# A change to a kernel

A Trainium2 kernel in Tile for eight cores. Each change is traced through the code before it is run; then its result is given, and at the end why.

## The inputs

From the reference program:

~~~python
kernel_name = 'mk_seq_postln_d1_jaxref_r4_49c945'
_drawn_inputs = setup_float32
def setup_float32(seed: int=0):
    np.random.seed(seed)
    _w = jnp.asarray
    def _L0_attn_setup():
        import jax, jax.numpy as jnp
        import numpy as np
        DIM_MODEL = 512
        DQK = 64
        DV = 64
        NUM_HEADS = 32
        NUM_GROUPS = 8
        H_PER_G = NUM_HEADS // NUM_GROUPS
        ROPE_THETA = 10000.0
        RMS_EPS = 1e-06
        def _rope(x):
            d = x.shape[-1]
            s = x.shape[-2]
            inv_freq = 1.0 / ROPE_THETA ** (jnp.arange(0, d, 2, dtype=jnp.float32) / d)
            ang = jnp.arange(s, dtype=jnp.float32)[:, None] * inv_freq[None, :]
            cos, sin = (jnp.cos(ang), jnp.sin(ang))
            x1, x2 = (x[..., :d // 2], x[..., d // 2:])
            return jnp.concatenate([x1 * cos - x2 * sin, x2 * cos + x1 * sin], axis=-1)
        key = jax.random.key(0)
        k1, k2, k3 = jax.random.split(key, 3)
        b, s = (2, 512)
        concat = NUM_HEADS * DQK + NUM_GROUPS * (DQK + DV)
        x = jax.random.normal(k1, (b, s, DIM_MODEL), dtype=jnp.float32)
        w_in = jax.random.normal(k2, (concat, DIM_MODEL), dtype=jnp.float32) * DIM_MODEL ** (-0.5)
        w_out = jax.random.normal(k3, (DIM_MODEL, NUM_HEADS * DV), dtype=jnp.float32) * (NUM_HEADS * DV) ** (-0.5)
        rms_w = jnp.ones((DIM_MODEL,), dtype=jnp.float32)
        return {'x': x, 'w_in': w_in, 'w_out': w_out, 'rms_w': rms_w}
    _L0_attn_in = _L0_attn_setup()
    def _L0_ffn_setup():
        import jax, jax.numpy as jnp
        import numpy as np
        def ternary_quantize(t, threshold, scale):
            return jnp.where(t > threshold, scale, jnp.where(t < -threshold, -scale, 0.0)).astype(t.dtype)
        key = jax.random.key(0)
        k1, k2, k3 = jax.random.split(key, 3)
        B, S, D = (4, 1024, 512)
        x = jax.random.normal(k1, (B, S, D), dtype=jnp.float32)
        weight = jax.random.normal(k2, (D, D), dtype=jnp.float32) * 0.02
        rram_variation = jax.random.normal(k3, (D, D), dtype=jnp.float32) * 0.05
        return {'x': x, 'weight': weight, 'rram_variation': rram_variation}
    _L0_ffn_in = _L0_ffn_setup()
    _d = {'L0_attn_x': _L0_attn_in['x'], 'L0_attn_w_in': _L0_attn_in['w_in'], 'L0_attn_w_out': _L0_attn_in['w_out'], 'L0_attn_rms_w': _L0_attn_in['rms_w'], 'L0_ffn_weight': _L0_ffn_in['weight'], 'L0_ffn_rram_variation': _L0_ffn_in['rram_variation']}
    _x0 = _d['L0_attn_x']
    _d['L0_attn_x'] = jax.random.normal(jax.random.fold_in(jax.random.key(0), 1), (2, 1024, 512), dtype=_x0.dtype)
    del _x0
    return _d
def setup_float32(seed=0):
    import zlib
    import numpy as np
    out = dict(_drawn_inputs(seed))
    spreads = {'L0_attn_rms_w': (1.0, 0.2)}
    factors = {}
    for name, (base, spread) in spreads.items():
        noise = np.random.default_rng([zlib.crc32(name.encode()), seed]).standard_normal(out[name].shape)
        drawn = base * np.exp(spread * noise) if base else spread * noise
        out[name] = jnp.asarray(drawn.astype(out[name].dtype))
    for name, factor in factors.items():
        out[name] = (out[name] * factor).astype(out[name].dtype)
    return out
def setup_inputs():
    return {k: jnp.asarray(v).astype(jnp.bfloat16) for k, v in setup_float32(0).items()}
~~~

## The kernel

This version passes the check below.

~~~python
import numpy as np
import ml_dtypes
from concourse import mybir, bass
from concourse.libnrt import (PhysicalAddress, get_dma_mask_from_physical, logical_to_physical_core_id)
ET = mybir.EngineType
T0 = (0, 512, 768, 896)
NT = (4, 2, 1, 1)
NS = (1, 2, 4, 4)
SAFE = 1e18
AF = mybir.ActivationFunctionType
OP = mybir.AluOpType
BF = mybir.dt.bfloat16
F32 = mybir.dt.float32
bf16 = ml_dtypes.bfloat16
def input_shard_spec():
    return {
        "L0_attn_x": ("core_a", None, None),
        "L0_attn_w_out": (None, ("core_b", "hbm")),
    }
def _peer(arm, r):
    lg = arm.logical - arm.logical % 8 + r
    ph = logical_to_physical_core_id(lg, arm.node_id_4, trn_type="TRN2")
    pa = PhysicalAddress.from_phys(ph, node_id=arm.node_id_4)
    return pa, get_dma_mask_from_physical(int(arm) % 128, ph)
def _pick(mask, lo, n):
    e = [k for k in range(16) if mask >> k & 1]
    return sum(1 << k for k in e[lo:lo + n])
def _tables():
    d, s = 64, 1024
    inv = 1.0 / 10000.0 ** (np.arange(0, d, 2, dtype=np.float32) / d)
    ang = np.arange(s, dtype=np.float32)[:, None] * inv[None, :].astype(np.float32)
    cos, sin = np.cos(ang).T, np.sin(ang).T
    c = np.concatenate([cos] * 4, 0)
    sn = np.concatenate([-sin, sin, -sin, sin], 0)
    ident = np.eye(128, dtype=np.float32)
    rot = np.zeros((128, 128), np.float32)
    for m in range(128):
        rot[m ^ 32, m] = 1.0
    half = (np.arange(128)[:, None] // 64 == np.arange(128)[None, :] // 64).astype(np.float32)
    pair = np.concatenate([(np.arange(128)[:, None] % r == np.arange(128)[None, :] % r) * (r / 128) for r in (64, 32)], 1)
    return c.astype(bf16), sn.astype(bf16), np.concatenate([ident, rot, 2 * ident, half], 1).astype(bf16), pair.astype(np.float32)
def kernel(tc, ins, outs):
    nc = tc.nc
    x, w_in, w_out = ins["L0_attn_x"], ins["L0_attn_w_in"], ins["L0_attn_w_out"]
    rms_w, fw, fv = ins["L0_attn_rms_w"], ins["L0_ffn_weight"], ins["L0_ffn_rram_variation"]
    out = outs[0]
    tcos, tsin, tmat, tpair = _tables()
    dcos = nc.inline_tensor(tcos, name="tcos")
    dsin = nc.inline_tensor(tsin, name="tsin")
    dmat = nc.inline_tensor(tmat, name="tmat")
    dpair = nc.inline_tensor(tpair, name="tpair")
    def mm(o, l, r, start, stop):
        nc.tensor.matmul(o, lhsT=l, rhs=r, start=start, stop=stop, skip_group_check=True)
    with (
        tc.tile_pool(name="const", bufs=1) as cp,
        tc.tile_pool(name="work", bufs=2) as wp,
        tc.tile_pool(name="psS", bufs=2, space=bass.MemoryType.PSUM) as psS,
        tc.tile_pool(name="psO", bufs=2, space=bass.MemoryType.PSUM) as psO,
        tc.tile_pool(name="psM", bufs=2, space=bass.MemoryType.PSUM) as psM,
        tc.manual_schedule(engines={ET.PE, ET.Activation, ET.SP, ET.Pool, ET.DVE}),
    ):
        xT = cp.tile([128, 4, 1024], BF, name="xT")
        wraw = cp.tile([128, 4, 768], BF, name="wraw")
        rw = cp.tile([128, 4], BF, name="rw")
        mats = cp.tile([128, 512], BF, name="mats")
        ident, rotm, ident2, half = (mats[:, i * 128:(i + 1) * 128] for i in range(4))
        cosT = cp.tile([128, 1024], BF, name="cosT")
        sinT = cp.tile([128, 1024], BF, name="sinT")
        x0 = cp.tile([128, 2, 512], BF, name="x0")
        nc.scalar.dma_start(out=mats[:], in_=dmat[:, :])
        nc.scalar.dma_start(out=x0[:], in_=x[0, 0:256, :].rearrange("(j p) m -> p j m", p=128))
        sq4 = nc.sync.partition_id() % 4
        nc.sync.dma_start_transpose(out=wraw[:, :, 512:640], in_=w_in[bass.ds(sq4 * 128 + 2048, 128), :])
        nc.sync.dma_start_transpose(out=wraw[:, :, 0:512], in_=w_in[bass.ds(sq4 * 512, 512), :])
        nc.sync.dma_start_transpose(out=wraw[:, :, 640:768], in_=w_in[bass.ds(sq4 * 128 + 2560, 128), :])
        nc.scalar.dma_start(out=rw[:], in_=rms_w[:].rearrange("(k p) -> p k", p=128))
        nc.scalar.dma_start(out=cosT[:, 0:256], in_=dcos[:, 0:256])
        nc.scalar.dma_start(out=sinT[:, 0:256], in_=dsin[:, 0:256])
        nc.scalar.preload_act_table_set("natural_log_exp_and_others")
        for b in range(1, 4):
            nc.sync.dma_start_transpose(out=xT[:, :, b * 256:(b + 1) * 256], in_=x[0, b * 256:(b + 1) * 256, :])
        nc.sync.dma_start(out=cosT[:, 256:1024], in_=dcos[:, 256:1024])
        nc.sync.dma_start(out=sinT[:, 256:1024], in_=dsin[:, 256:1024])
        woT = cp.tile([128, 4, 512], BF, name="woT")
        fT = cp.tile([128, 4, 512], BF, name="fT")
        vT = cp.tile([128, 4, 512], BF, name="vT")
        nc.sync.dma_start_transpose(out=woT[:], in_=w_out[:, :])
        nc.sync.dma_start_transpose(out=fT[:], in_=fw[:, :])
        nc.sync.dma_start_transpose(out=vT[:], in_=fv[:, :])
        pair = cp.tile([128, 256], F32, name="pair")
        xres = [cp.tile([128, 512 // NS[e]], BF, name=f"xres{e}") for e in range(4)]
        def load_res():
            nc.sync.dma_start(out=pair[:], in_=dpair[:, :])
            nc.sync.dma_start(out=xres[0][:], in_=x[0, bass.ds(sq4 * 128, 128), :])
            for e in range(1, 4):
                n, w = 128 // NS[e], 512 // NS[e]
                for o in range(NS[e]):
                    nc.sync.dma_start(out=xres[e][n * o:n * o + n, :],
                                      in_=x[0, bass.ds(sq4 * n + T0[e], n), o * w:(o + 1) * w])
        eps6 = cp.tile([128, 1], F32, name="eps6")
        nc.vector.memset(eps6[:], 1e-6)
        eps5 = cp.tile([128, 1], F32, name="eps5")
        nc.vector.memset(eps5[:], 1e-5)
        ln33 = cp.tile([128, 1], F32, name="ln33")
        nc.vector.memset(ln33[:], float(np.log(0.33)))
        ones = cp.tile([128, 128], BF, name="ones")
        nc.vector.memset(ones[:], 1.0)
        zeros = cp.tile([128, 512], BF, name="zeros")
        nc.vector.memset(zeros[:], 0.0)
        v1 = cp.tile([128, 8, 2, 65], BF, name="v1")
        nc.vector.memset(v1[:, :, :, 64:65], 1.0)
        rcv = [cp.tile([128, 4, 512 // NS[e]], BF, name=f"rcv{e}") for e in range(4)]
        g = [cp.tile([128, 2 * NT[e], 512], BF, name=f"g{e}") for e in range(4)]
        wT = cp.tile([128, 6, 4, 128], BF, name="wT")
        qk = cp.tile([128, 5, 1024], BF, name="qk")
        ob = cp.tile([128, 8, 512], BF, name="ob")
        oT = cp.tile([128, 4, 1024], BF, name="oT")
        wfT = cp.tile([128, 4, 512], BF, name="wfT")
        rb, cs, s4s, qss, qrs = {}, {}, {}, {}, {}
        def clear(e):
            nc.gpsimd.memset(g[e][:], 0.0)
        def scale_w(f):
            if f in (0, 5):
                o, i = wT[:, f], wraw[:, :, 512 + 128 * (f // 5):640 + 128 * (f // 5)]
                (nc.gpsimd if f == 5 else nc.vector).tensor_tensor(
                    out=o, in0=i, in1=rw[:].unsqueeze(2).to_broadcast([128, 4, 128]), op=OP.mult)
            else:
                (nc.gpsimd if f == 4 else nc.vector).tensor_tensor(out=wT[:, f].rearrange("p k (g d) -> p k g d", g=2),
                                        in0=wraw[:, :, 0:512].rearrange("p k (g h d) -> p h k g d", g=2, h=4)[:, f - 1],
                                        in1=rw[:].unsqueeze(2).unsqueeze(3).to_broadcast([128, 4, 2, 64]), op=OP.mult)
        def prep0(b):
            bs = slice(b * 256, (b + 1) * 256)
            sq = wp.tile([128, 4, 256], BF, name="sq")
            if b == 0:
                pt = psM.tile([128, 4, 256], BF, name="ptx", tag="M")
                for j in range(2):
                    for k in range(4):
                        nc.tensor.transpose(pt[:, k, j * 128:(j + 1) * 128], x0[:, j, k * 128:(k + 1) * 128], ident)
                nc.vector.tensor_copy(out=xT[:, :, bs], in_=pt[:])
                nc.scalar.activation(out=sq[:], in_=pt[:], func=AF.Square)
                s4s[b] = sq
                return
            nc.scalar.activation(out=sq[:], in_=xT[:, :, bs], func=AF.Square)
            s2 = wp.tile([128, 2, 256], BF, name="s2")
            nc.vector.tensor_tensor(out=s2[:], in0=sq[:, 0:2, :], in1=sq[:, 2:4, :], op=OP.add)
            s4 = wp.tile([128, 1, 256], BF, name="s4")
            nc.vector.tensor_tensor(out=s4[:], in0=s2[:, 0:1, :], in1=s2[:, 1:2, :], op=OP.add)
            s4s[b] = s4
        def prep1(b):
            bs = slice(b * 256, (b + 1) * 256)
            s4 = s4s.pop(b)
            nk = s4.shape[1]
            ps = psM.tile([128, 258], F32, name="pss", tag="M")
            for k in range(nk):
                mm(ps[:, 0:256], ones[:], s4[:, k, :], k == 0, k == nk - 1)
            for j in range(2):
                for k in range(nk):
                    mm(ps[:, 256 + j:257 + j], s4[:, k, j * 128:(j + 1) * 128], ones[:, 0:1], k == 0, k == nk - 1)
            lr = wp.tile([128, 258], F32, name="lr")
            nc.scalar.activation(out=lr[:], in_=ps[:], func=AF.Ln, scale=1.0 / 512, bias=eps6[:])
            r = cp.tile([128, 258], F32, name=f"rb{b}")
            nc.scalar.activation(out=r[:], in_=lr[:], func=AF.Exp, scale=-0.5)
            c = cp.tile([128, 2, 256], BF, name=f"cs{b}")
            eng = nc.gpsimd if b else nc.vector
            eng.tensor_tensor(out=c[:, 0, :], in0=cosT[:, bs], in1=r[:, 0:256], op=OP.mult)
            eng.tensor_tensor(out=c[:, 1, :], in0=sinT[:, bs], in1=r[:, 0:256], op=OP.mult)
            rb[b], cs[b] = r, c
        early = {}
        def proj(b, f0, n, part=None):
            bs = slice(b * 256, (b + 1) * 256)
            ps = early.pop(b, None)
            done = int(ps is not None)
            if not done:
                ps = psM.tile([128, 512], F32, name="ps", tag="M")
            for j in range(done, part or n):
                for k in range(4):
                    mm(ps[:, j * 256:(j + 1) * 256], wT[:, f0 + j, k, :], xT[:, k, bs], k == 0, k == 3)
            if part:
                early[b] = ps
                return
            if n == 1:
                for j in range(2):
                    for k in range(4):
                        mm(ps[:, 256 + j * 128:384 + j * 128], xT[:, k, b * 256 + j * 128:b * 256 + (j + 1) * 128],
                           wT[:, 5, k, :], k == 0, k == 3)
            if b not in qss:
                qss[b] = wp.tile([128, 5, 256], BF, name="qs")
            nc.scalar.copy(out=qss[b][:, f0:f0 + n, :], in_=ps[:, 0:n * 256].rearrange("p (j t) -> p j t", j=n))
            if n == 1:
                for j in range(2):
                    nc.vector.tensor_scalar(out=v1[:, 2 * b + j, :, 0:64],
                                            in0=ps[:, 256 + j * 128:384 + j * 128].rearrange("p (g d) -> p g d", g=2),
                                            scalar1=rb[b][:, 256 + j:257 + j], scalar2=None, op0=OP.mult)
        def rotate(b):
            qrs[b] = wp.tile([128, 5, 256], BF, name="qr")
            for i in range(4):
                nc.sync.dma_start(out=qrs[b][32 * i:32 * i + 32], in_=qss[b][32 * (i ^ 1):32 * (i ^ 1) + 32])
        def rope(b, f0, n):
            bs = slice(b * 256, (b + 1) * 256)
            qs = qss[b][:, f0:f0 + n, :]
            if b in qrs:
                pr = qrs[b][:, f0:f0 + n, :]
            else:
                pt = psM.tile([128, 512], F32, name="pr", tag="M")
                mm(pt[:, 0:n * 256], rotm, qs.rearrange("p j t -> p (j t)"), True, True)
                pr = pt[:, 0:n * 256].rearrange("p (j t) -> p j t", j=n)
            c = cs[b]
            cb = c[:, 0, :].unsqueeze(1).to_broadcast([128, n, 256])
            sb = c[:, 1, :].unsqueeze(1).to_broadcast([128, n, 256])
            t1 = wp.tile([128, 5, 256], BF, name="t1")
            nc.vector.tensor_tensor(out=t1[:, 0:n], in0=qs, in1=cb, op=OP.mult)
            t2 = wp.tile([128, 5, 256], BF, name="t2")
            nc.vector.tensor_tensor(out=t2[:, 0:n], in0=pr, in1=sb, op=OP.mult)
            nc.vector.tensor_tensor(out=qk[:, f0:f0 + n, bs], in0=t1[:, 0:n], in1=t2[:, 0:n], op=OP.add)
        fu = {}
        def ffn_weights(i):
            a, step = divmod(i, 5)
            f, o = fT[:, a, :], wfT[:, a, :]
            if step == 0:
                fu[a] = [wp.tile([128, 512], BF, name=n) for n in ("ft", "fu")]
            t, u = fu[a]
            if step == 0:
                nc.vector.tensor_scalar(out=t[:], in0=f, scalar1=0.2, scalar2=None, op0=OP.is_gt)
            elif step == 1:
                nc.vector.tensor_scalar(out=u[:], in0=f, scalar1=-0.2, scalar2=None, op0=OP.is_lt)
            elif step == 2:
                nc.vector.tensor_tensor(out=u[:], in0=u[:], in1=t[:], op=OP.subtract)
            elif step == 3:
                nc.vector.tensor_scalar(out=t[:], in0=vT[:, a, :], scalar1=-1 / 0.6, scalar2=None, op0=OP.mult)
            else:
                nc.vector.tensor_tensor(out=o, in0=u[:], in1=t[:], op=OP.add)
        chunks = ((0, 2), (2, 2), (4, 2), (6, 1), (7, 1))
        its = []
        for c, (b0, nb) in enumerate(chunks):
            for h in range(4):
                if nb == 2:
                    its += [(c, h, (b0, b0 + 1), i == 0, i == c) for i, b0 in enumerate([2 * c] + list(range(0, 2 * c, 2)))]
                else:
                    n0 = b0 - 4
                    its += [(c, h, (b0,) + tuple(range(n0)), True, False), (c, h, tuple(range(n0, b0)), False, True)]
        P, po = {}, {}
        rls = cp.tile([128, 8, 4, 2], F32, name="rls")
        def qk_it(n):
            c, h, kbs, diag, last = its[n]
            b0, nb = chunks[c]
            s = psS.tile([128, 2, 512], F32, name="s", tag="S")
            m = 0
            for j, kb in enumerate(kbs):
                q0 = 128 if kb == b0 + 1 else 0
                w = nb * 128 - q0
                for gg in range(2):
                    sl = slice(64 * gg, 64 * gg + 64)
                    mm(s[:, gg, m:m + w], qk[sl, 0, kb * 128:(kb + 1) * 128],
                       qk[sl, 1 + h, b0 * 128 + q0:(b0 + nb) * 128], True, True)
                m += w
            p = wp.tile([128, 2, 512], BF, name="p", bufs=5)
            nc.scalar.activation(out=p[:, :, 0:m], in_=s[:, :, 0:m], func=AF.Exp, scale=0.125)
            if diag:
                if nb == 2:
                    pd = p[:].rearrange("p g (s q) -> p g s q", s=2)[:, :, :, 0:128]
                    pat = [[0, 2], [0, 2], [1, 128]]
                else:
                    pd, pat = p[:, :, 0:128], [[0, 2], [1, 128]]
                nc.gpsimd.affine_select(out=pd, in_=pd, pattern=pat, base=0,
                                        channel_multiplier=-1, compare_op=OP.is_ge, fill=0.0)
            P[n] = p
        def pv_it(n):
            c, h, kbs, diag, last = its[n]
            b0, nb = chunks[c]
            if diag:
                po[c, h] = psO.tile([128, 2, 2, 65], F32, name="po")
            p = P.pop(n)
            first = diag
            m = 0
            for kb in kbs:
                skip = kb == b0 + 1
                for gg in range(2):
                    for qb in range(skip, nb):
                        col = m + (qb - skip) * 128
                        mm(po[c, h][:, gg, qb, :], p[:, gg, col:col + 128], v1[:, kb, gg, :], first, last)
                        first = False
                m += (nb - skip) * 128
            if last:
                o = po.pop((c, h))
                rl = rls[:, b0:b0 + nb, h, :].rearrange("p q (g o) -> p g q o", o=1)
                nc.vector.reciprocal(out=rl, in_=o[:, :, 0:nb, 64:65])
                nc.vector.tensor_tensor(
                    out=ob[:, b0:b0 + nb, :].rearrange("p q (g h d) -> p g q h d", g=2, h=4)[:, :, :, h, :],
                    in0=o[:, :, 0:nb, 0:64], in1=rl.to_broadcast([128, 2, nb, 64]), op=OP.mult)
        cnt = cp.tile([128, 4], mybir.dt.int32, name="cnt")
        parts = ((0, 4), (4, 6), (6, 7), (7, 8))
        def check(i):
            a, b = parts[i]
            v = rls[:, a:b].rearrange("p t h g -> p (t h g)")
            ok = wp.tile([128, 32], F32, name="ok")[:, 0:8 * (b - a)]
            nc.vector.tensor_scalar(out=ok, in0=v, scalar1=SAFE, scalar2=None, op0=OP.is_le)
            nc.vector.scalar_tensor_tensor(out=ok, in0=v, scalar=1 / SAFE, in1=ok, op0=OP.is_ge, op1=OP.mult)
            safe = wp.tile([128, 1], BF, name="safe")
            nc.vector.tensor_reduce(out=safe[:], in_=ok, axis=mybir.AxisListType.X, op=OP.min)
            go["safe"] = safe
        def vote(i):
            n = (psS if i == 3 else psM).tile([128, 1], F32, name="n", tag="S" if i == 3 else "M")
            mm(n[:], ones[:], go["safe"][:], True, True)
            nc.vector.tensor_copy(out=cnt[:, i:i + 1], in_=n[:])
        def fence(i):
            ta, tb = parts[i]
            rv = nc.values_load(cnt[0:1, i:i + 1], min_val=0, max_val=128)
            with tc.If(rv < 128, preferred_fallthrough_block=False):
                mask = wraw[:].rearrange("p a b -> p (a b)")[:, 0:1920]
                nc.vector.memset(mask, 0.0)
                nc.gpsimd.affine_select(out=mask, in_=mask, pattern=[[-1, 1920]], base=896, channel_multiplier=1,
                                        compare_op=OP.is_ge, fill=-3e38)
                kz = xT[:, 0:2, :]
                nc.vector.memset(kz, 0.0)
                for gg in range(2):
                    sl = slice(64 * gg, 64 * gg + 64)
                    nc.vector.tensor_copy(out=kz[sl, gg, :], in_=qk[sl, 0, :])
                with tc.For_i(ta, tb, 1) as t:
                    with tc.For_i(0, 4, 1) as h:
                        for gg in range(2):
                            s = psS.tile([128, 1024], F32, name="s", tag="S")
                            for k0 in (0, 512):
                                mm(s[:, k0:k0 + 512], qk[:, bass.ds(h + 1, 1), bass.ds(t * 128, 128)], kz[:, gg, k0:k0 + 512], True, True)
                            sc = wp.tile([128, 1024], F32, name="sc", bufs=1)
                            nc.vector.tensor_tensor(out=sc[:], in0=s[:], in1=mask[:, bass.ds(896 - t * 128, 1024)], op=OP.add)
                            mx = wp.tile([128, 1], F32, name="mx")
                            nc.vector.reduce_max(out=mx[:], in_=sc[:], axis=mybir.AxisListType.X)
                            nc.vector.tensor_scalar(out=mx[:], in0=mx[:], scalar1=-0.125, scalar2=None, op0=OP.mult)
                            pr = wp.tile([128, 1024], BF, name="ps_", bufs=1)
                            l = wp.tile([128, 1], F32, name="l")
                            nc.scalar.activation(out=pr[:], in_=sc[:], func=AF.Exp, scale=0.125, bias=mx[:], accum_out=l[:])
                            pt = psM.tile([128, 8, 128], BF, name="ptl", tag="M")
                            for k in range(8):
                                nc.tensor.transpose(pt[:, k, :], pr[:, k * 128:(k + 1) * 128], ident)
                            pT = wp.tile([128, 8, 128], BF, name="pT", bufs=1)
                            nc.vector.tensor_copy(out=pT[:], in_=pt[:])
                            o = psM.tile([128, 64], F32, name="o", tag="M")
                            for k in range(8):
                                mm(o[:], pT[:, k, :], v1[:, k, gg, 0:64], k == 0, k == 7)
                            nc.vector.reciprocal(out=l[:], in_=l[:])
                            nc.vector.tensor_scalar(out=ob[:, bass.ds(t, 1), bass.ds(h * 64 + gg * 256, 64)], in0=o[:].unsqueeze(1),
                                                    scalar1=l[:], scalar2=None, op0=OP.mult)
                for k in range(4):
                    with tc.For_i(ta, tb, 1) as t:
                        pt = psM.tile([128, 128], BF, name="ptt", tag="M")
                        nc.tensor.transpose(pt[:], ob[:, bass.ds(t, 1), k * 128:(k + 1) * 128], ident)
                        nc.vector.tensor_copy(out=oT[:, k, bass.ds(t * 128, 128)], in_=pt[:])
                with tc.For_i(ta, tb, 1) as t:
                    ps = psM.tile([128, 512], F32, name="pw", tag="M")
                    for k in range(4):
                        mm(ps[:], oT[:, k, bass.ds(t * 128, 128)], woT[:, k, :], k == 0, k == 3)
                    nc.vector.tensor_copy(out=snd[i][:, bass.ds(t - ta, 1), :], in_=ps[:].unsqueeze(1))
        def turn(c, hp, pool=psM, tag="M"):
            b0, nb = chunks[c]
            pt = pool.tile([128, 2, 256], BF, name="pt", tag=tag)
            for gg in range(2):
                for qb in range(nb):
                    o = gg * 256 + hp * 128
                    nc.tensor.transpose(pt[:, gg, qb * 128:(qb + 1) * 128], ob[:, b0 + qb, o:o + 128], ident)
            nc.vector.tensor_copy(out=oT[:].rearrange("p (g hp) t -> p hp g t", g=2)[:, hp, :, b0 * 128:(b0 + nb) * 128],
                                  in_=pt[:, :, 0:nb * 128])
        def stats(z, e, res):
            st = wp.tile([128, 6], F32, name="st")
            nc.vector.bn_stats(out=st[:], in_=z)
            mv = wp.tile([128, 2], F32, name="mv")
            nc.vector.bn_aggr(out=mv[:], in_=st[:])
            lv = wp.tile([128, 1], F32, name="lv")
            if NS[e] == 1:
                yield
                yield
                nc.scalar.activation(out=lv[:], in_=mv[:, 1:2], func=AF.Ln, bias=eps5[:])
                res.extend([mv[:, 0:1], lv])
                return
            nc.vector.scalar_tensor_tensor(out=mv[:, 1:2], in0=mv[:, 0:1], scalar=mv[:, 0:1], in1=mv[:, 1:2],
                                           op0=OP.mult, op1=OP.add)
            yield
            pm = (psO if e == 3 else psM).tile([128, 2], F32, name="pm", tag="po" if e == 3 else "M")
            mm(pm[:], pair[:, 64 * NS[e] - 128:64 * NS[e]], mv[:], True, True)
            yield
            m2 = wp.tile([128, 2], F32, name="m2")
            nc.vector.tensor_copy(out=m2[:], in_=pm[:])
            nv = wp.tile([128, 1], F32, name="nv")
            nc.vector.scalar_tensor_tensor(out=nv[:], in0=m2[:, 0:1], scalar=m2[:, 0:1], in1=m2[:, 1:2],
                                           op0=OP.mult, op1=OP.subtract)
            nc.scalar.activation(out=lv[:], in_=nv[:], func=AF.Ln, scale=-1.0, bias=eps5[:])
            res.extend([m2[:, 0:1], lv])
        with tc.tile_pool(name="keep", bufs=1) as kp:
          go = {}
          snd = {}
          for i in range(4):
              go[f"K{i}"], go[f"V{i}"], go[f"F{i}"] = (lambda f=f, i=i: f(i) for f in (check, vote, fence))
          def run(tokens):
            for t in tokens.split():
                f, arg = t[0], t[1:]
                if f == "q":
                    qk_it(int(arg))
                elif f == "p":
                    pv_it(int(arg))
                elif f in "ABC":
                    proj(int(arg), 2 * "ABC".index(f), 2 if f != "C" else 1)
                elif f in "abc":
                    rope(int(arg), 2 * "abc".index(f), 2 if f != "c" else 1)
                elif f == "R":
                    rotate(int(arg))
                elif f == "r":
                    rope(int(arg), 0, 5)
                elif f == "W":
                    pw = psM.tile([128, 512], F32, name="pw", tag="M")
                    for _ in range(int(arg)):
                        mm(pw[:], ones[:], zeros[:], True, True)
                elif f == "Z":
                    clear(int(arg))
                elif f == "H":
                    with tc.high_priority(offset=int(arg.split(":")[0])):
                        run(arg.split(":")[1].replace(",", " "))
                elif f == "k":
                    proj(int(arg), 0, 2, 1)
                elif t == "L":
                    load_res()
                elif f == "w":
                    scale_w(int(arg))
                elif f == "s":
                    prep0(int(arg))
                elif f == "S":
                    prep1(int(arg))
                elif f == "f":
                    ffn_weights(int(arg))
                elif f == "T":
                    turn(int(arg[0]), int(arg[1]))
                else:
                    for _ in range(int(t.split("*")[1]) if "*" in t else 1):
                        go[t.split("*")[0]]()
          run("Z0 W4 s0 w0 W3 k0 w1 w2 w4 w5 Z3 Z2 Z1 w3 S0 A0 B0 a0 s1 C0 S1 b0 A1 s2 c0 B1 q0 C1 R1 q1 s3 S2 A2 q2 q3 r1 p0 p1 B2 C2 R2 p2 p3 S3")
          run("q4 q5 A3 q6 q7 p4 p5 B3 q8 q9 r2 p6 p7 C3 R3 L q10 q11 p8 p9 T00 T01 q12 q13 p10 p11 r3")
          with tc.collective(replica_groups=[list(range(8))],
                             shared_outs=[t[:] for t in rcv + g], sems=8) as cc:
            def part0(e, t, ks=(0, 2, 1, 3)):
                t0 = T0[e] + t * 128
                nh = 2 if e == 3 else 1
                if (e, t) not in go:
                    go[e, t] = [psM.tile([128, 512], F32, name="pw", tag="M") for _ in range(nh)]
                w = 512 // nh
                for k in ks:
                    for i, ps in enumerate(go[e, t]):
                        mm(ps[:, 0:w], oT[:, k, t0:t0 + 128], woT[:, k, i * w:(i + 1) * w], k == 0, k == 3)
            def part1(e, t, eng):
                if e not in snd:
                    snd[e] = kp.tile([128, NT[e], 512], BF, name=f"snd{e}")
                ps = go.pop((e, t))
                w = 512 // len(ps)
                for i, p_ in enumerate(ps):
                    (nc.scalar.copy if eng[i] == "a" else nc.vector.tensor_copy)(out=snd[e][:, t, i * w:(i + 1) * w], in_=p_[:, 0:w])
            def send(e):
                for arm in tc.SwitchCoreId([ET.Pool]):
                    me = arm.logical % 8
                    tr = []
                    def put(s, d, pa, mask):
                        tr.append(bass.RemoteDMATransfer(
                            srcs=[bass.Src(s)], dsts=[bass.Dst(d, rid=pa.rid, pnc=pa.pnc, write_sem=cc.sems[e].sem)],
                            dma_engine_mask=mask))
                    n, w = 128 // NS[e], 512 // NS[e]
                    for i in range(4):
                        pa, m = _peer(arm, me - me % 4 + i)
                        r = n * i
                        for o in range(NS[e]):
                            put(snd[e][r % 128:r % 128 + n, r // 128, o * w:(o + 1) * w], rcv[e][n * o:n * o + n, me % 4, :],
                                pa, _pick(m, 4 * i + 4 // NS[e] * o, 4 // NS[e]))
                    cc.remote_dma_fused(tr)
            def receive(e):
                cc.wait_inc(cc.sems[e], 16, acquire=[rcv[e][:]], expected_ns=3500)
            def tail(e):
                last = e == 3
                ns = NS[e]
                n, w = 128 // ns, 512 // ns
                z = (psS if last else psM).tile([128, 512], F32, name="z", tag="S" if last else "M")[:, 0:w]
                mm(z, ident2, xres[e][:], True, False)
                for i in range(4):
                    mm(z, ident, rcv[e][:, i, :], False, i == 3)
                if not last:
                    zs = wp.tile([128, 512], F32, name="zs")[:, 0:w]
                    nc.scalar.copy(out=zs, in_=z)
                    z = zs
                yield
                res = []
                yield from stats(z, e, res)
                mean, lv = res
                sd = wp.tile([128, 1], F32, name="sd")
                rs = wp.tile([128, 1], F32, name="rs")
                nc.scalar.activation(out=sd[:], in_=lv[:], func=AF.Exp, scale=0.5, bias=ln33[:])
                nc.scalar.activation(out=rs[:], in_=lv[:], func=AF.Exp, scale=-0.5)
                yield
                lo = wp.tile([128, 1], F32, name="lo")
                nc.vector.tensor_tensor(out=lo[:], in0=mean, in1=sd[:], op=OP.subtract)
                a = wp.tile([128, 512], BF, name="a")[:, 0:w]
                nc.vector.tensor_scalar(out=a, in0=z, scalar1=mean, scalar2=sd[:], op0=OP.subtract, op1=OP.is_gt)
                nq = wp.tile([128, 512], BF, name="nq")[:, 0:w]
                nc.vector.scalar_tensor_tensor(out=nq, in0=z, scalar=lo[:], in1=a, op0=OP.is_lt, op1=OP.subtract)
                yield
                nb = w // 128
                pt = psM.tile([128, 4, 128], BF, name="pt2", tag="M")
                for k in range(nb):
                    nc.tensor.transpose(pt[:, k, :], nq[:, k * 128:(k + 1) * 128], ident)
                nqT = wp.tile([128, 4, 128], BF, name="nqT")
                nc.vector.tensor_copy(out=nqT[:, 0:nb, :], in_=pt[:, 0:nb, :])
                yield
                x1 = wp.tile([128, 512], F32, name="x1")[:, 0:w]
                nc.vector.tensor_scalar(out=x1, in0=z, scalar1=mean, scalar2=rs[:], op0=OP.subtract, op1=OP.mult)
                hp = (psS if last else psM).tile([128, 512], F32, name="hp", tag="S" if last else "M")[:, 0:w]
                for k in range(4):
                    for o in range(ns):
                        mm(hp[n * o:n * o + n], nqT[:, k % nb, n * (k // nb):n * (k // nb) + n], wfT[:, k, o * w:(o + 1) * w],
                           k == 0, k == 3)
                yield
                z2 = wp.tile([128, 512], F32, name="z2")[:, 0:w]
                nc.vector.scalar_tensor_tensor(out=z2, in0=hp, scalar=0.3, in1=x1, op0=OP.mult, op1=OP.add)
                res = []
                yield from stats(z2, e, res)
                mean, lv = res
                rs = wp.tile([128, 1], F32, name="rs2")
                nc.scalar.activation(out=rs[:], in_=lv[:], func=AF.Exp, scale=-0.5)
                yield
                o_ = kp.tile([128, w], BF, name=f"o{e}")
                nc.vector.tensor_scalar(out=o_[:], in0=z2, scalar1=mean, scalar2=rs[:], op0=OP.subtract, op1=OP.mult)
                yield
                for arm in tc.SwitchCoreId([ET.Pool]):
                    me = arm.logical % 8
                    pa, m = _peer(arm, 0)
                    tr = []
                    def put(s, d, lo_, n_):
                        tr.append(bass.RemoteDMATransfer(
                            srcs=[bass.Src(s)], dsts=[bass.Dst(d, rid=pa.rid, pnc=pa.pnc, write_sem=cc.sems[4 + e].sem)],
                            dma_engine_mask=_pick(m, lo_, n_)))
                    r = n * (me % 4)
                    slot = NT[e] * (me // 4) + r // 128
                    np_ = max(2, ns)
                    for i in range(np_):
                        o, f = i * ns // np_, i * 512 // np_
                        put(o_[n * o:n * o + n, f - o * w:f - o * w + 512 // np_],
                            g[e][r % 128:r % 128 + n, slot, f:f + 512 // np_], 8 // np_ * i, 8 // np_)
                    cc.remote_dma_fused(tr)
                yield
                for arm in tc.SwitchCoreId([ET.Pool]):
                    if arm.logical % 8 == 0:
                        cc.wait_inc(cc.sems[4 + e], 64, acquire=[g[e][:]], expected_ns=3500)
                nt = NT[e]
                for b in range(2):
                    nc.sync.dma_start(out=out[b, T0[e]:T0[e] + nt * 128, :].rearrange("(j p) m -> p j m", p=128),
                                      in_=g[e][:, nt * b:nt * b + nt, :])
                yield
            for e in range(4):
                it = tail(e)
                go[f"t{e}"] = lambda it=it: next(it)
                go[f"X{e}"] = lambda e=e: send(e)
                go[f"Y{e}"] = lambda e=e: receive(e)
                for t in range(4):
                    go[f"m{e}{t}"] = lambda e=e, t=t: part0(e, t)
                    go[f"e{e}{t}av"] = lambda e=e, t=t: part1(e, t, "av")
                    go[f"e{e}{t}a"] = lambda e=e, t=t: part1(e, t, "a")
                    go[f"e{e}{t}v"] = lambda e=e, t=t: part1(e, t, "v")
            go["g3"] = lambda: part0(3, 0, (0, 2))
            go["G3"] = lambda: part0(3, 0, (1, 3))
            go["U4"] = lambda: turn(4, 1, psS, "S")
            run("K0 q14 q15 p12 p13 T10 T11 f0 f1 q16 q17 f2 f3 m00 e00a p14 p15 V0 f4 m01 e01v q18 q19 m02 e02a p16 p17 f5 m03 e03v q20 q21 F0 X0 p18 q22 f6 f7 f8 f9 p19 q23 f10 f11 f12 f13 "
                "p20 p21 f14 q24 q25 f15 f16 f17 p22 p23 f18 f19 q26 q27 T20 T21 K1 p24 p25 Y0 t0 q28 q29 t0*2 m10 e10a V1 m11 e11v p26 p27 t0 q30 F1 q31 X1 t0 p28 p29 "
                "q32 q33 t0 p30 p31 q34 t0 T30 T31 K2 q35 p32 t0*2 m20 e20v V2 q36 p33 F2 q37 X2 t0 Y1 t1 t0 p34 t0 t1 p35 q38 t1 q39 p36 t1 p37 t0 T40 t1 p38 t1 Y2 t2 p39 t1*2 g3 U4 K3 V3 G3 e30av F3 X3 "
                "t1 t2 t1 t2 t1*2 t2*4 Y3 t3 t2 t3 t2 t3 t2 t3 t2*2 t3 t1 t3*2 t2 t3*6")
~~~

## The check

Each version is built for the chip and then run in the instruction-level simulator with its race detector on. The run must end, and the outputs must be finite and agree with the reference within bounds. A version can fail by a data race, a semaphore race, a deadlock, NaN or inf, wrong values, a read of memory that it has not written, or a refusal by the build. The simulator fills memory that was never written with NaN and refuses most reads of bytes that still belong to an earlier tile. Tile gives a tile its slot at its first write; tiles of one tag take their slots in the order in which the code first writes them, while other ready work may be reordered; a deadlock over slots is found when the kernel is built. The race detector takes semaphore waits and drains, with what follows from them, as order. Queue order serves between TensorE's matmuls and transposes, except in the row-tile case below; on another engine it does not order a compute instruction's write after an earlier compute instruction's read, whatever the distance. It also counts as data races, when nothing orders them, two engines on one PSUM bank and 32-partition quadrant, reads included; two matmuls from different row tiles of one tiling mode into one bank and quadrant; and two Pool instructions in which different Q7 cores both read or both write the same 16 partitions, the cores being counted from each operand's start partition. A wait on an engine's compute instruction covers its earlier compute instructions. Most reads of SBUF or PSUM bytes last written under another tensor's name are refused, padding included.

## Change 1, to the kernel above

~~~diff
--- before.py
+++ after.py
@@ -561,6 +561,6 @@
             go["G3"] = lambda: part0(3, 0, (1, 3))
             go["U4"] = lambda: turn(4, 1, psS, "S")
             run("K0 q14 q15 p12 p13 T10 T11 f0 f1 q16 q17 f2 f3 m00 e00a p14 p15 V0 f4 m01 e01v q18 q19 m02 e02a p16 p17 f5 m03 e03v q20 q21 F0 X0 p18 q22 f6 f7 f8 f9 p19 q23 f10 f11 f12 f13 "
-                "p20 p21 f14 q24 q25 f15 f16 f17 p22 p23 f18 f19 q26 q27 T20 T21 K1 p24 p25 Y0 t0 q28 q29 t0*2 m10 e10a V1 m11 e11v p26 p27 t0 q30 F1 q31 X1 t0 p28 p29 "
-                "q32 q33 t0 p30 p31 q34 t0 T30 T31 K2 q35 p32 t0*2 m20 e20v V2 q36 p33 F2 q37 X2 t0 Y1 t1 t0 p34 t0 t1 p35 q38 t1 q39 p36 t1 p37 t0 T40 t1 p38 t1 Y2 t2 p39 t1*2 g3 U4 K3 V3 G3 e30av F3 X3 "
-                "t1 t2 t1 t2 t1*2 t2*4 Y3 t3 t2 t3 t2 t3 t2 t3 t2*2 t3 t1 t3*2 t2 t3*6")
+                "p20 p21 f14 q24 q25 f15 f16 f17 p22 p23 K1 q26 q27 T20 V1 T21 p24 p25 Y0 q28 q29 m10 e10a t0 m11 e11v p26 p27 q30 F1 q31 X1 f18 f19 t0*2 p28 p29 t0 "
+                "q32 q33 p30 p31 K2 q34 T30 V2 T31 t0 q35 p32 m20 t0 q36 p33 e20v F2 q37 X2 p34 t0 q38 p35 t0 Y1 t1 q39 p36 t0*2 p37 T40 t0*2 p38 t1 p39 K3 g3 U4 V3 G3 e30av F3 X3 t0 t1 "
+                "t1 Y2 t2 t1 t2 t1 t2 t1 t2*2 t1 t2 t1 t2 t1 t2 t1 t2 t1 t2 Y3 t3 t2*2 t3 t1 t3*2 t2 t3*9")
~~~

### Trace

1. The diff rewrites only two scheduling strings.
 - First changed line: `K1` moves ahead of `q26`, `V1` lands between `T20` and `T21`, `f18 f19` move behind `X1`, and the `t0` steps start after `e10a`.
 - Second: `K2`, `V2`, `m20`, `e20v`, `F2`, `X2`, `Y1` and `T40` shift against `t0`/`t1`; the g3..X3 tail part now precedes most `t1` steps.
 - Third: `t1`, `t2` and `t3` are interleaved anew.
 - Touched: tags M, S, po and the work tags (bufs 2; p has 5, the fence's `sc`, `ps_` and `pT` have 1), `cnt`, `go["safe"]`, `wfT`, sems 0-7. No shape, operand or pool changes.

2. Generator counts. One `tail` has 13 yields on both `stats` paths, so a 14th `next` would raise. t0: 1, 2-3, 4, 5, 6, 7, 8, 9-10, 11-12, 13 after `X3`: 13. t1: 1 after `Y1`, 2 after `p38`, 3 after `X3`, 4 to 12 on the last line, 13 after the second `t3`: 13. t2: 1, 2, 3, 4-5, 6, 7, 8, 9, 10, 11-12, 13. t3: 1, 2, 3-4, 5-13. All steps run and none overruns.

3. Producers before consumers. `its` gives chunk 2 numbers 12-23, chunk 3 24-31, chunk 4 32-39. Does `K1` read `rls[:, 4:6]` too early? It follows `p23`. `K2` follows `p31`, `K3` follows `p39`. Each `V` reads `go["safe"]` before the next `K` replaces it, and each `F` follows its `V`. `T20 T21` come before `m10`; `T30 T31` before `m20`. `T40` needs heads 0 and 1 (through `p35`) and follows `p37`. `U4` follows `p39` and precedes `G3`, which needs k = 1, 3. `g3` needs k = 0, 2, which `T40` writes.

4. Are `snd` and `wfT` ready? `e10a`, `e11v` precede `F1`, then `X1`; `e20v F2 X2` and `e30av F3 X3` hold. `wfT` is first read at t0 step 7, behind `p34`; `f19` is traced before t0 step 2. `ft`/`fu` of a = 3 stay live over `F1`, but the fence allocates neither and writes neither `fT` nor `vT`.

5. Tag M, two slots, engines in manual order: would a third tile be wanted while two are held with later readers?
 - `m20` holds one until `e20v`; t0 step 6 takes the other for `pt2` and drops it in the same step.
 - t0 step 7 holds `hp` to step 8; only `q38 p35` lie between, using S and po. `F2` finds M empty, so its `ptl` and `o` fit.
 - `g3` takes both slots until `e30av`. Between, `U4` passes `psS`, and `V3` chooses `psS` through `i == 3`. Before `g3`, t1 is at step 2, which holds no PSUM. `F3` comes after `e30av`.
 - t1 step 3 holds `pm` until 4. Then t2 step 3 `pm` and t1 step 7 `hp` fill both; t2 step 4 reads the first, t1 step 8 the second, before t2 step 6 asks for `pt2`.
 - t1 step 9 `pm` and t2 step 7 `hp` fill both; t1 step 10 and t2 step 8 free them before t2 step 9.
 - t3 uses S for `z` and `hp`, po for `pm`, M only at step 6.
 No request meets a full tag whose holders are read later.

6. Work tags. `zs` lives from step 1 to 7: `zs` of t0 ends before t1 step 1, then t1 and t2 overlap, two. `mv` of t0 lives 2 to 7, alone; later ones live one step or so. `m2` lives 4 to 7 and 10 to 11: t2 step 4 follows t1 step 7, and t1 step 10 follows t2 step 7, so never above two. `rs` and `rs2` follow the same pattern. `z2` (8 to 11): t1 and t2, two; t3 step 8 is later. `nq`, `nqT`, `x1` span one step boundary, two at most.

7. Tag p, five buffers. After `q27` 24-27 are pending; after `q29` 26-29; after `q31` 28-31; after `q33` 30-33; after `q35` 32-35; after `q39` 36-39. Four at most. The po tile closes within each `p` pair, or over a single pending head, before the next diag.

8. Cross-core waits. Every `Y e` follows `X e` on each core, and core 0's wait on sem 4+e at step 13 follows step 12 of that tail. Could core 0's t0 step 13 stall another core's t0 step 12? That step needs `Y1` at most, hence `X1`, which core 0 has issued already. t1 step 12 precedes `Y3` on every core. `Y3` needs only `X3`, and core 0 issues that before its first step-13 wait. The wait graph is acyclic; thresholds 16 and 64 and the sems per e are unaltered.

9. Races. PSUM conflicts: tiles held together occupy separate slots, hence separate banks, and the PSUM page's per-bank `first_mm` clearing cannot cross from `m20` to `pt2`. Matmuls on 64-row slices write one bank per `gg`, and a reused S slot waits for its reader. `rcv`, `g`, `snd`, `o_` have one writer phase each, with acquires before the reads. New Pool instructions: none.

10. Nothing found fails. The riskiest new access is t1's `hp` allocation in M while t2's `pm` is held; t2 step 4, `nc.vector.tensor_copy(out=m2[:], in_=pm[:])`, frees it before another request. Remaining doubt lies in unseen scheduler behaviour around the fences. The forecast is a pass.

Verdict before the run: it passes the check (chance of passing: 85 in 100).

### Result

The version passed the check.

## Why change 1 passed

A near version deadlocked:

~~~text
concourse.bass_interp.DeadlockException: Deadlock detected!
Tile ptl_4112 (needed by I-4069, BassTileConditionalBlock from kernel.py::308) is waiting for a slot of tag 'M' of pool 'psM' (bufs=2); only 1 of that tag's slots is held (by pm_4053), but this control-flow block can't start until as many are free as its body uses.
If the tiles on a line above must be live at the same time, raise bufs= for their tag or give some of them another tag.
Core 0, ins I-4245, BassTileSwitchBlock from kernel.py::454 deadlocked waiting for instruction I-4244, InstTensorCopy from kernel.py::352 to complete in instruction I-4245
[cut]
~~~

From that version to this one:

~~~diff
--- before.py
+++ after.py
@@ -563,4 +563,4 @@
             run("K0 q14 q15 p12 p13 T10 T11 f0 f1 q16 q17 f2 f3 m00 e00a p14 p15 V0 f4 m01 e01v q18 q19 m02 e02a p16 p17 f5 m03 e03v q20 q21 F0 X0 p18 q22 f6 f7 f8 f9 p19 q23 f10 f11 f12 f13 "
                 "p20 p21 f14 q24 q25 f15 f16 f17 p22 p23 K1 q26 q27 T20 V1 T21 p24 p25 Y0 q28 q29 m10 e10a t0 m11 e11v p26 p27 q30 F1 q31 X1 f18 f19 t0*2 p28 p29 t0 "
-                "q32 q33 p30 p31 K2 q34 T30 V2 T31 t0 q35 p32 m20 t0 q36 p33 e20v F2 q37 X2 p34 t0 q38 p35 t0 Y1 t1 q39 p36 t0*2 p37 T40 t0*2 p38 t1 p39 K3 g3 U4 V3 G3 e30av t1 F3 X3 t0 "
+                "q32 q33 p30 p31 K2 q34 T30 V2 T31 t0 q35 p32 m20 t0 q36 p33 e20v F2 q37 X2 p34 t0 q38 p35 t0 Y1 t1 q39 p36 t0*2 p37 T40 t0*2 p38 t1 p39 K3 g3 U4 V3 G3 e30av F3 X3 t0 t1 "
                 "t1 Y2 t2 t1 t2 t1 t2 t1 t2*2 t1 t2 t1 t2 t1 t2 t1 t2 t1 t2 Y3 t3 t2*2 t3 t1 t3*2 t2 t3*9")
~~~

The tightest place is the last fence, `F3`. Its `tc.If` body writes tiles of tag M in `psM` (`ptl` and `o`, later `ptt` and `pw`). By the near version's message, such a block "can't start until as many are free as its body uses", so both M slots must be empty. That rule comes from the message, not from a skill page.

In the near version `t1` stood between `e30av` and `F3`. After the `t1` steps following `Y1` and `p38`, that was its third step, `mm(pm[:], pair[...], mv[:], True, True)`, which for e = 1 puts `pm` in `psM`. Its last reader, `nc.vector.tensor_copy(out=m2[:], in_=pm[:])`, belongs to step 4, the first `t1` of the last string, behind `F3` in the manual order. So `pm_4053` held one M slot, the block waited for it, and the copy waited behind the block. The switch block that core 0 reports is likely the send of `X3`, waiting for the fence's copy into `snd`.

The passing version reads `e30av F3 X3 t0 t1`. At `F3`, `t1` is at step 2 and holds no PSUM, and `e30av` has emptied both `pw` tiles. M is therefore empty. At `F1` and `F2` it is empty too.

On a chip. No chip run of this version is shown, and a pass in the simulator leaves that open.

The trace in hindsight. The forecast was right. Step 5 came near it: "Before `g3`, t1 is at step 2, which holds no PSUM" and "`F3` comes after `e30av`" hold in both versions; what the near version breaks is that t1 is still at step 2 at `F3`. Its question, whether a third tile is wanted while two are held, was too narrow: one held tile was enough to stop the block. Step 10 therefore ranked t1's `hp` beside t2's `pm` above the real edge.

Step 6 is false in "later ones live one step or so": t0's second `mv` lives from step 8 to step 11, where `o_` reads its mean. It is still alone, since t1 writes `mv` after t0 step 12. Step 1 is false in "only two scheduling strings": the diff rewrites three lines of the last `run`, as the step's own list shows. Step 9's "one writer phase each" leaves out `clear`, which zeroes `g` before the remote writes, and the fence, which may rewrite `snd` before its send; the change moves neither past its send.

The other recounts hold: 13 steps per tail, four pending p tiles at most. The pass settles step 10's doubt about the fences, for the build and simulator.

To carry over. When a reordered manual schedule moves steps around a conditional block, list every tile held across the block in each tag its body uses; one held tile whose reader comes after the block deadlocks it if the body needs all the slots.
